# A change to a kernel

A Trainium2 kernel in Tile for eight cores. Each change is traced through the code before it is run; then its result is given, and at the end why.

## The inputs

From the reference program:

~~~python
kernel_name = 'mk_adaln_ffn_d1_seqx_r4_b1276e'
~~~

The reference program's inputs, by name, type and shape, before any split over the cores:

~~~text
x: bfloat16 [4, 512, 512]
fside_BxSxS_0: bfloat16 [4, 512, 512]
cond_512: bfloat16 [4, 128]
L0_cond_w: bfloat16 [512]
L0_cond_u: bfloat16 [512]
L0_ffn_gate_w: bfloat16 [32, 512]
L0_ffn_bias_corr: bfloat16 [32]
L0_ffn_up_w: bfloat16 [32, 256, 512]
L0_ffn_down_w: bfloat16 [32, 512, 256]
L0_ffn_shared_up_w: bfloat16 [1024, 512]
L0_ffn_shared_down_w: bfloat16 [512, 1024]
~~~

## The kernel

This version passes the check below.

~~~python
import numpy as np
from concourse import mybir
import concourse.bass as bass
from concourse.libnrt import ArmIdentity, get_dma_mask_from_physical
A = mybir.AluOpType
AF = mybir.ActivationFunctionType
BF = mybir.dt.bfloat16
F16 = mybir.dt.float16
F32 = mybir.dt.float32
I32 = mybir.dt.int32
ALL = [list(range(8))]
CORES = ("core_a", "core_b", "hbm")
LN_FLOOR = float(np.log(1e-8))
NT = 2048
DUMP = NT + 1
def input_shard_spec():
    return {
        "x": (("core_a", "core_b"), "hbm", None),
        "fside_BxSxS_0": (("core_a", "core_b"), None, None),
        "cond_512": (("core_a", "core_b"), None),
        "L0_ffn_up_w": (CORES, None, None),
        "L0_ffn_down_w": (CORES, None, None),
    }
def _consts():
    p = np.arange(128)
    ident = np.eye(128)
    notlater = -(p[:, None] >= p[None, :]).astype(np.float64)
    cb = np.concatenate([ident, notlater, np.ones((128, 128))], 1)
    hi = np.arange(32).repeat(4)[None].repeat(128, 0)
    lo = np.arange(8).repeat(4)[None].repeat(128, 0)
    tok = (np.arange(16)[None, :, None] * 128 + p[:, None, None] + 1).repeat(4, 2).reshape(128, 64)
    sel = np.zeros((128, 4, 128))
    for g in range(4):
        sel[p, g, g * 32 + p // 4] = 1
    blk = np.zeros((128, 16, 4))
    blk[p, :, p % 4] = 1
    ch = np.concatenate([hi, lo, sel.reshape(128, 512), blk.reshape(128, 64), tok], 1)
    tiny = -(np.arange(32) + 1) * 1e-30
    reset = np.ones((4, 16))
    reset[:, 0] = 0
    dump = DUMP + p[:, None] + 128 * (np.arange(8) // 4)[None, :]
    cf = np.concatenate([tiny[None].repeat(128, 0), reset.reshape(1, 64).repeat(128, 0), dump], 1)
    half = np.zeros((2, 128, 258))
    half[0, :, :256] = np.arange(256)
    half[1, :, :256] = 255 - np.arange(256)
    half[1, :, 256] = 1
    half[0, :, 257] = 1
    return cb, ch, cf, half
def kernel(tc, ins, outs):
    nc = tc.nc
    out = outs[0]
    pa_of = {arm.logical: arm.pa for arm in (ArmIdentity(k, n=128) for k in range(128))}
    ins = {k: v[tuple(slice(None) for _ in v.shape)] for k, v in ins.items()}
    cb_np, ch_np, cf_np, half_np = _consts()
    cb_d = nc.inline_tensor(cb_np.astype(mybir.dt.np(BF)), name="cb")
    ch_d = nc.inline_tensor(ch_np.astype(np.float16), name="ch")
    cf_d = nc.inline_tensor(cf_np.astype(np.float32), name="cf")
    half_d = nc.inline_tensor(half_np.astype(mybir.dt.np(BF)), name="halfc")
    x, fs, cond = ins["x"], ins["fside_BxSxS_0"], ins["cond_512"]
    w_i, u_i = ins["L0_cond_w"], ins["L0_cond_u"]
    gate, bias = ins["L0_ffn_gate_w"], ins["L0_ffn_bias_corr"]
    up_w, dn_w = ins["L0_ffn_up_w"], ins["L0_ffn_down_w"]
    sup, sdn = ins["L0_ffn_shared_up_w"], ins["L0_ffn_shared_down_w"]
    PE, ACT, DVE, POOL = (
        mybir.EngineType.PE, mybir.EngineType.Activation, mybir.EngineType.DVE, mybir.EngineType.Pool,
    )
    with (
        tc.sbuf_pool(name="sb", bufs=1) as sb,
        tc.psum_pool(name="ps", bufs=1) as ps,
        tc.tile_pool(name="dr", bufs=1, space=bass.MemoryType.DRAM) as dr,
        tc.manual_schedule(engines={PE, ACT, DVE, POOL, mybir.EngineType.SP}),
    ):
        nc.scalar.preload_act_table_set("natural_log_exp_and_others")
        pid = nc.sync.partition_id()
        hsel = nc.sync.snap(pid % 2)
        fo = sb.tile([128, 2, 512], BF, name="fo")
        fm = sb.tile([128, 2, 512], BF, name="fm")
        xs = sb.tile([128, 2, 512], BF, name="xs")
        hc = sb.tile([128, 258], BF, name="hc")
        flag = sb.tile([128, 2], F32, name="flag")
        cb = sb.tile([128, 384], BF, name="cb_s")
        ch = sb.tile([128, 736], F16, name="ch_s")
        val = sb.tile([128, 2, 64], F16, name="val")
        cf = sb.tile([128, 104], F32, name="cf_s")
        cond_b = sb.tile([128, 128], BF, name="cond_b")
        wu = sb.tile([8, 128], BF, name="wu")
        gw = sb.tile([32, 512], BF, name="gw")
        bias_b = sb.tile([128, 32], BF, name="bias_b")
        nc.scalar.dma_start(out=cond_b[:], in_=cond.to_broadcast([128, 128]))
        nc.scalar.dma_start(out=wu[0:4, :], in_=w_i.rearrange("(c p) -> c p", p=128))
        nc.scalar.dma_start(out=cb[:], in_=cb_d[:, :])
        nc.sync.dma_start(
            out=fo[:], in_=fs[0, bass.ds((1 - hsel) * 256, 256), :].rearrange("(a p) d -> p a d", p=128)
        )
        nc.sync.dma_start(out=hc[:], in_=half_d[bass.ds(hsel, 1), :, :].rearrange("o p f -> (o p) f"))
        nc.sync.dma_start(
            out=fm[:], in_=fs[0, bass.ds(hsel * 256, 256), :].rearrange("(a p) d -> p a d", p=128)
        )
        nc.sync.dma_start(out=xs[:], in_=x[0].rearrange("(a p) d -> p a d", p=128))
        nc.gpsimd.dma_start(out=wu[4:8, :], in_=u_i.rearrange("(c p) -> c p", p=128))
        nc.sync.dma_start(out=gw[:], in_=gate[:, :])
        nc.sync.dma_start(out=bias_b[:], in_=bias.unsqueeze(0).to_broadcast([128, 32]))
        ident, nlater, ones_b = cb[:, 0:128], cb[:, 128:256], cb[:, 256:384]
        sup_n = sb.tile([128, 8, 512], BF, name="sup_n")
        sdn_n = sb.tile([128, 4, 1024], BF, name="sdn_n")
        up_n = [sb.tile([128, 2, 512], BF, name=f"up_n{e}") for e in range(4)]
        dn_n = [sb.tile([128, 4, 256], BF, name=f"dn_n{e}") for e in range(4)]
        nc.sync.dma_start(out=sup_n[:], in_=sup[:, :].rearrange("(a p) d -> p a d", p=128))
        for e in range(4):
            nc.sync.dma_start(out=up_n[e][:], in_=up_w[e].rearrange("(a p) d -> p a d", p=128))
            nc.sync.dma_start(out=dn_n[e][:], in_=dn_w[e].rearrange("(a p) d -> p a d", p=128))
        nc.sync.dma_start(out=cf[:], in_=cf_d[:, :])
        nc.sync.dma_start(out=ch[:], in_=ch_d[:, 0:736])
        nc.sync.dma_start(out=val[:, 0, :], in_=ch_d[:, 736:800])
        yd = dr.tile([NT + 1 + 256, 512], BF, name="yd")
        parts = [dr.tile([NT + 1 + 256, 512], BF, name=f"part{g}") for g in range(2)]
        zer = sb.tile([128, 2, 512], BF, name="zer")
        wrm = sb.tile([128, 256], BF, name="wrm")
        nc.vector.memset(wrm[:], 0.0)
        w_ps = ps.tile([128, 256], F32, name="w_ps", tag="tr", bufs=2)
        for q in range(12):
            nc.tensor.matmul(w_ps[:], lhsT=wrm[:, 0:128], rhs=wrm[:], start=True, stop=True)
        nc.gpsimd.memset(zer[:], 0.0)
        nc.sync.dma_start(out=yd[DUMP : DUMP + 256, :].rearrange("(a p) d -> p a d", p=128), in_=zer[:])
        def clear(eng, g, q):
            r0 = 1 + 256 * q
            eng.dma_start(out=parts[g][r0 : r0 + 256, :].rearrange("(a p) d -> p a d", p=128), in_=zer[:])
        nc.sync.dma_start(out=sdn_n[:], in_=sdn[:, :].rearrange("(a p) d -> p a d", p=128))
        for q in range(7):
            clear(nc.sync, 0, q)
        s0 = sb.tile([128, 4], F32, name="s0")
        tfv = sb.tile([128, 1], F32, name="tfv")
        mixv = sb.tile([128, 2], F32, name="mixv")
        lmix = sb.tile([128, 2], F32, name="lmix")
        ewc = sb.tile([128, 4], F32, name="ewc")
        ucol = sb.tile([128, 4], F32, name="ucol")
        c30 = sb.tile([128, 1], F32, name="c30")
        nc.vector.memset(c30[:], 30.0)
        lndc = sb.tile([128, 4], F32, name="lndc")
        dcol = sb.tile([128, 4], F32, name="dcol")
        nc.vector.reduce_sum(out=s0[:, 0:1], in_=cond_b[:], axis=mybir.AxisListType.X)
        nc.vector.tensor_scalar(out=s0[:, 1:2], in0=s0[:, 0:1], scalar1=-1.0, scalar2=80.0, op0=A.mult, op1=A.min)
        nc.scalar.activation(s0[:, 2:3], s0[:, 1:2], AF.Exp)
        wu_ps = ps.tile([128, 8], BF, name="wu_ps", tag="sm")
        nc.tensor.transpose(wu_ps[:], wu[:], ident[0:8, 0:8])
        nc.scalar.activation(ewc[:], wu_ps[:, 0:4], AF.Exp)
        for q in range(4):
            nc.tensor.matmul(w_ps[:], lhsT=wrm[:, 0:128], rhs=wrm[:], start=True, stop=True)
        nc.vector.tensor_scalar(out=s0[:, 3:4], in0=s0[:, 2:3], scalar1=1.0, scalar2=None, op0=A.add)
        nc.vector.reciprocal(tfv[:], s0[:, 3:4])
        nc.vector.tensor_scalar(out=mixv[:, 0:1], in0=tfv[:], scalar1=0.5, scalar2=0.5, op0=A.mult, op1=A.add)
        nc.vector.tensor_scalar(out=mixv[:, 1:2], in0=tfv[:], scalar1=0.2, scalar2=0.8, op0=A.mult, op1=A.add)
        nc.scalar.activation(lmix[:], mixv[:], AF.Ln)
        nc.vector.tensor_scalar(out=ucol[:], in0=wu_ps[:, 4:8], scalar1=-1.0, scalar2=30.0, op0=A.mult, op1=A.add)
        nc.vector.tensor_scalar(out=lndc[:], in0=ewc[:], scalar1=-1.0, scalar2=lmix[:, 0:1], op0=A.mult, op1=A.add)
        nc.vector.tensor_scalar(out=lndc[:], in0=lndc[:], scalar1=-1e4, scalar2=None, op0=A.max)
        nc.scalar.activation(dcol[:], lndc[:], AF.Exp)
        jl = sb.tile([128, 4, 256], F32, name="jl")
        def d_jl(c, eng):
            eng.tensor_scalar(out=jl[:, c, :], in0=hc[:, 0:256], scalar1=lndc[:, c : c + 1], scalar2=None, op0=A.mult)
        nc.vector.tensor_copy(out=flag[:], in_=hc[:, 256:258])
        d_jl(0, nc.vector)
        fill = [w_ps]
        def keep_warm(n):
            for q in range(n):
                nc.tensor.matmul(fill[0][:], lhsT=wrm[:, 0:128], rhs=wrm[:], start=True, stop=True)
        idf = sb.tile([128, 128], F32, name="idf")
        ko_ps = ps.tile([128, 4, 256], BF, name="ko_ps", tag="tr", bufs=2)
        km_ps = ps.tile([128, 4, 256], BF, name="km_ps", tag="st", bufs=3)
        k_ps = ps.tile([128, 4, 256], BF, name="k_ps", tag="st", bufs=3)
        x_ps = ps.tile([128, 4, 256], BF, name="x_ps", tag="st", bufs=3)
        kmn = sb.tile([128, 2, 512], BF, name="kmn")
        xcl = sb.tile([128, 2, 512], BF, name="xcl")
        def flip(dst, src):
            for c in range(4):
                for a in range(2):
                    nc.tensor.transpose(
                        dst[:, c, a * 128 : a * 128 + 128], src[:, a, c * 128 : c * 128 + 128], ident
                    )
        flip(ko_ps, fo)
        arg = sb.tile([128, 4, 256], F32, name="arg")
        pw = sb.tile([128, 4, 256], F32, name="pw")
        car = sb.tile([128, 4, 2], F32, name="car")
        carF = sb.tile([128, 4, 2], F32, name="carF")
        fb = sb.tile([128, 2, 4, 2, 256], F32, name="fb", tag="b16b")
        fw, bw = fb[:, 0], fb[:, 1]
        so = sb.tile([128, 2, 4, 2, 256], F32, name="so", tag="b16c")
        src, own = so[:, 0], so[:, 1]
        work = sb.tile([128, 2, 4, 256], F32, name="work")
        lsg, eu = work[:, 0], work[:, 1]
        zz = sb.tile([128, 4, 256], F32, name="zz")
        y32 = sb.tile([128, 4, 256], F32, name="y32")
        y16 = sb.tile([128, 4, 256], BF, name="y16")
        kc = sb.tile([128, 4, 256], BF, name="kc")
        gT = sb.tile([128, 4, 32], F32, name="gT")
        def d_arg(c):
            nc.vector.scalar_tensor_tensor(arg[:, c, :], ko_ps[:, c, :], 30.0, jl[:, c, :], A.min, A.add)
            nc.scalar.activation(pw[:, c, :], arg[:, c, :], AF.Exp, accum_out=car[:, c, 1:2])
        def d_car(c0, n=2):
            for c in range(c0, c0 + n):
                nc.vector.scalar_tensor_tensor(
                    arg[:, c, :], pw[:, c, :], 1.0, ko_ps[:, c, :], A.mult, A.mult, accum_out=car[:, c, 0:1]
                )
            cs = slice(c0, c0 + n)
            nc.vector.tensor_scalar(out=carF[:, cs], in0=car[:, cs], scalar1=flag[:, 0:1], scalar2=None, op0=A.mult)
            nc.vector.scalar_tensor_tensor(
                bw[:, cs, :, 255], car[:, cs], flag[:, 1:2], dcol[:, cs].unsqueeze(2).to_broadcast([128, n, 2]),
                A.mult, A.mult,
            )
        def a_src(c0, n=2):
            cs = slice(c0, c0 + n)
            nc.scalar.activation(src[:, cs, 1, :], km_ps[:, cs, :], AF.Exp)
        def a_kc(c0):
            nc.scalar.copy(kc[:, c0 : c0 + 2, :], k_ps[:, c0 : c0 + 2, :])
        def a_eu(c):
            nc.scalar.activation(eu[:, c, :], k_ps[:, c, :], AF.Relu, scale=-1.0, bias=ucol[:, c : c + 1])
            nc.scalar.activation(eu[:, c, :], eu[:, c, :], AF.Exp, scale=-1.0, bias=c30[:])
        def a_lsg(c0):
            cs = slice(c0, c0 + 2)
            nc.scalar.activation(lsg[:, cs], x_ps[:, cs], AF.Exp, scale=-1.0)
            nc.scalar.activation(lsg[:, cs], lsg[:, cs], AF.Ln, bias=1.0)
        def p_src(c):
            nc.gpsimd.tensor_tensor(out=src[:, c, 0, :], in0=src[:, c, 1, :], in1=kc[:, c, :], op=A.mult)
        def p_own(c):
            nc.gpsimd.tensor_tensor(out=own[:, c, 0, :], in0=eu[:, c, :], in1=kc[:, c, :], op=A.mult)
        def p_add(c, n):
            other = eu[:, c, :] if n else own[:, c, 0, :]
            nc.gpsimd.tensor_tensor(out=own[:, c, n, :], in0=other, in1=fw[:, c, n, :], op=A.add)
        def scan_f(c, n):
            nc.vector.tensor_tensor_scan(
                fw[:, c, n, :], dcol[:, c : c + 1].to_broadcast([128, 256]), src[:, c, n, :], carF[:, c, n : n + 1],
                A.mult, A.add,
            )
        def scan_b(c, n):
            nc.vector.tensor_tensor_scan(
                bw[:, c, n, 254::-1], src[:, c, n, 255:0:-1], dcol[:, c : c + 1].to_broadcast([128, 255]),
                bw[:, c, n, 255:256], A.add, A.mult,
            )
        sums = {}
        def add_up(c, n):
            t = ps.tile([128, 256], F32, name=f"sum{n}", tag=f"acc{n}")
            sums[c, n] = t
            terms = (own, bw)
            for q, term in enumerate(terms):
                nc.tensor.matmul(t[:], lhsT=idf[:], rhs=term[:, c, n, :], start=(q == 0), stop=(q == len(terms) - 1))
        lg_ps = ps.tile([128, 2, 32], F32, name="lg_ps", tag="sm")
        yst = {}
        def d_zz(c):
            nc.vector.scalar_tensor_tensor(zz[:, c, :], arg[:, c, :], LN_FLOOR, lsg[:, c, :], A.max, A.add)
            nc.scalar.activation(zz[:, c, :], zz[:, c, :], AF.Exp, scale=-1.0, bias=lmix[:, 1:2])
        def d_y(c, total=None):
            total = sums[c, 0][:] if total is None else total
            nc.vector.tensor_tensor(out=y32[:, c, :], in0=total, in1=zz[:, c, :], op=A.mult)
            for a in range(2):
                nc.tensor.matmul(
                    lg_ps[:, a, :], lhsT=y32[:, c, a * 128 : a * 128 + 128], rhs=gT[:, c, :],
                    start=(c == 0 and a == 0), stop=(c == 3 and a == 1), skip_group_check=True,
                )
            nc.scalar.copy(y16[:, c, :], y32[:, c, :])
        def y_flip(c):
            if c == 0:
                yst[0] = ps.tile([128, 2, 512], BF, name="y_ps", tag="st", bufs=3)
            for a in range(2):
                nc.tensor.transpose(
                    yst[0][:, a, c * 128 : c * 128 + 128], y16[:, c, a * 128 : a * 128 + 128], ident
                )
        supT = sb.tile([128, 4, 1024], BF, name="supT")
        sdnT = sb.tile([128, 8, 512], BF, name="sdnT")
        upT = [sb.tile([128, 4, 256], BF, name=f"upT{e}") for e in range(4)]
        dnT = [sb.tile([128, 2, 512], BF, name=f"dnT{e}") for e in range(4)]
        def evict(eng, dst, tp):
            if eng is nc.scalar:
                nc.scalar.copy(dst, tp)
            else:
                nc.vector.tensor_copy(out=dst, in_=tp)
        def w_sup(c):
            tp = ps.tile([128, 1024], BF, name="tp", tag="tr", bufs=2)
            for q in range(8):
                nc.tensor.transpose(tp[:, q * 128 : q * 128 + 128], sup_n[:, q, c * 128 : c * 128 + 128], ident)
            return tp
        def w_sup_out(c, tp, eng=nc.scalar):
            evict(eng, supT[:, c, :], tp[:])
        def w_sdn(q2, eng=nc.scalar):
            tp = ps.tile([128, 2, 512], BF, name="tp", tag="tr", bufs=2)
            for q in range(2):
                for c in range(4):
                    hq = 2 * q2 + q
                    nc.tensor.transpose(
                        tp[:, q, c * 128 : c * 128 + 128], sdn_n[:, c, hq * 128 : hq * 128 + 128], ident
                    )
            evict(eng, sdnT[:, 2 * q2 : 2 * q2 + 2, :], tp[:])
        def w_up(e, eng=nc.scalar):
            tp = ps.tile([128, 4, 256], BF, name="tp", tag="tr", bufs=2)
            for c in range(4):
                for h in range(2):
                    nc.tensor.transpose(
                        tp[:, c, h * 128 : h * 128 + 128], up_n[e][:, h, c * 128 : c * 128 + 128], ident
                    )
            evict(eng, upT[e][:], tp[:])
        def w_dn(e, eng=nc.scalar):
            tp = ps.tile([128, 2, 512], BF, name="tp", tag="tr", bufs=2)
            for h in range(2):
                for c in range(4):
                    nc.tensor.transpose(
                        tp[:, h, c * 128 : c * 128 + 128], dn_n[e][:, c, h * 128 : h * 128 + 128], ident
                    )
            evict(eng, dnT[e][:], tp[:])
        keep_warm(3)
        d_arg(0)
        nc.vector.tensor_scalar(out=kmn[:], in0=fm[:], scalar1=30.0, scalar2=None, op0=A.min)
        flip(km_ps, kmn)
        d_jl(1, nc.vector)
        d_arg(1)
        flip(k_ps, fm)
        nc.gpsimd.tensor_copy(out=idf[:], in_=ident)
        d_jl(2, nc.gpsimd)
        d_jl(3, nc.gpsimd)
        d_car(0, 1)
        a_src(0, 1)
        a_kc(0)
        a_src(1, 1)
        a_eu(0)
        a_eu(1)
        p_src(0)
        p_own(0)
        scan_f(0, 1)
        p_add(0, 1)
        p_src(1)
        nc.vector.tensor_scalar(out=xcl[:], in0=xs[:], scalar1=-80.0, scalar2=None, op0=A.max)
        keep_warm(6)
        flip(x_ps, xcl)
        keep_warm(8)
        g_ps = ps.tile([128, 4, 32], BF, name="g_ps", tag="tr", bufs=2)
        for c in range(4):
            nc.tensor.transpose(g_ps[:, c, :], gw[:, c * 128 : c * 128 + 128], ident[0:32, 0:32])
        scan_b(0, 1)
        d_car(1, 1)
        d_arg(2)
        d_arg(3)
        add_up(0, 1)
        a_lsg(0)
        nc.scalar.copy(gT[:], g_ps[:])
        a_src(2)
        scan_f(0, 0)
        p_add(0, 0)
        p_own(1)
        scan_b(0, 0)
        add_up(0, 0)
        nc.scalar.activation(arg[:, 0, :], sums[0, 1][:], AF.Ln)
        a_kc(2)
        a_eu(2)
        d_car(2)
        fill[0] = ps.tile([128, 256], F32, name="f_ps", tag="tr", bufs=2)
        keep_warm(4)
        tps = {}
        for c in range(1, 4):
            scan_f(c, 1)
            p_add(c, 1)
            if c == 1:
                p_src(2)
            scan_b(c, 1)
            d_zz(c - 1)
            if c == 1:
                a_eu(3)
                a_lsg(2)
            add_up(c, 1)
            if c > 1:
                tps[c - 2] = w_sup(c - 2)
                y_flip(c - 2)
                w_sup_out(c - 2, tps[c - 2])
            scan_f(c, 0)
            if c < 3:
                p_add(c, 0)
                p_own(c + 1)
            if c < 2:
                p_src(c + 2)
            nc.scalar.activation(arg[:, c, :], sums[c, 1][:], AF.Ln)
            if c < 3:
                keep_warm(2)
            d_y(c - 1)
            scan_b(c, 0)
            if c < 3:
                add_up(c, 0)
        nc.vector.tensor_tensor(out=own[:, 3, 0, :], in0=own[:, 3, 0, :], in1=fw[:, 3, 0, :], op=A.add)
        d_zz(3)
        y_flip(2)
        tps[2] = w_sup(2)
        nc.vector.tensor_tensor(out=own[:, 3, 0, :], in0=own[:, 3, 0, :], in1=bw[:, 3, 0, :], op=A.add)
        keep_warm(2)
        d_y(3, own[:, 3, 0, :])
        w_sup_out(2, tps[2])
        y_flip(3)
        ysend = sb.tile([128, 2, 512], BF, name="ysend")
        ydv = yd[1 : NT + 1, :].rearrange("(r a p) d -> p r a d", r=8, a=2)
        wall = sb.tile([128, 8, 2, 4], F32, name="wall")
        wsend = sb.tile([128, 8, 2, 4], F32, name="wsend")
        r1 = sb.tile([128, 2, 32], F32, name="r1")
        sc = sb.tile([128, 2, 32], F32, name="sc")
        scc = sb.tile([128, 2, 8, 4], F32, name="scc")
        nc.vector.tensor_scalar(out=r1[:], in0=lg_ps[:], scalar1=-1.0, scalar2=80.0, op0=A.mult, op1=A.min)
        nc.vector.tensor_copy(out=ysend[:, 0, :], in_=yst[0][:, 0, :])
        nc.scalar.activation(r1[:], r1[:], AF.Exp)
        nc.scalar.activation(r1[:], r1[:], AF.Ln, bias=1.0)
        nc.scalar.activation(sc[:], r1[:], AF.Exp, scale=-1.0)
        nc.scalar.copy(ysend[:, 1, :], yst[0][:, 1, :])
        nc.vector.tensor_tensor(
            out=scc[:].rearrange("p a g q -> p a (g q)"), in0=sc[:],
            in1=bias_b[:].unsqueeze(1).to_broadcast([128, 2, 32]), op=A.add,
        )
        hi = sb.tile([128, 16, 2], F32, name="hi")
        pr = sb.tile([128, 16, 2], F32, name="pr")
        g1 = sb.tile([128, 16], F32, name="g1")
        g2 = sb.tile([128, 16], F32, name="g2")
        gs = sb.tile([128, 2, 8], F32, name="gs")
        sv = scc[:].rearrange("p a g (h z) -> p (a g) h z", z=2)
        nc.vector.tensor_tensor(out=hi[:], in0=sv[:, :, :, 0], in1=sv[:, :, :, 1], op=A.max)
        nc.vector.tensor_tensor(out=pr[:], in0=sv[:, :, :, 0], in1=sv[:, :, :, 1], op=A.add)
        nc.vector.tensor_tensor(out=g1[:], in0=hi[:, :, 0], in1=hi[:, :, 1], op=A.add)
        nc.vector.tensor_tensor(out=g2[:], in0=pr[:, :, 0], in1=pr[:, :, 1], op=A.max)
        nc.vector.tensor_tensor(out=gs[:].rearrange("p a g -> p (a g)"), in0=g1[:], in1=g2[:], op=A.max)
        mx = sb.tile([128, 2, 8], F32, name="mx")
        gm = sb.tile([128, 2, 8], F32, name="gm")
        mk = sb.tile([128, 2, 32], F32, name="mk")
        for a in range(2):
            nc.vector.max(mx[:, a, :], gs[:, a, :])
        nc.vector.tensor_tensor(out=gm[:], in0=gs[:], in1=mx[:, :, 3:4].to_broadcast([128, 2, 8]), op=A.is_ge)
        nc.vector.tensor_tensor(
            out=mk[:].rearrange("p a (g q) -> p (a g) q", q=4), in0=scc[:].rearrange("p a g q -> p (a g) q"),
            in1=gm[:].rearrange("p a g -> p (a g)").unsqueeze(2).to_broadcast([128, 16, 4]), op=A.mult,
        )
        nc.vector.tensor_tensor(
            out=mk[:], in0=mk[:], in1=cf[:, 0:32].unsqueeze(1).to_broadcast([128, 2, 32]), op=A.add
        )
        mx2 = sb.tile([128, 2, 8], F32, name="mx2")
        wt = sb.tile([128, 2, 32], F32, name="wt")
        wsum = sb.tile([128, 2], F32, name="wsum")
        for a in range(2):
            nc.vector.max(mx2[:, a, :], mk[:, a, :])
        for a in range(2):
            nc.vector.scalar_tensor_tensor(
                wt[:, a, :], mk[:, a, :], mx2[:, a, 3:4], sc[:, a, :], A.is_ge, A.mult, accum_out=wsum[:, a : a + 1]
            )
        nc.vector.tensor_scalar(out=wsum[:], in0=wsum[:], scalar1=1e-20, scalar2=None, op0=A.add)
        nc.vector.reciprocal(wsum[:], wsum[:])
        for a in range(2):
            nc.vector.tensor_scalar(
                out=wsend[:, :, a, :], in0=wt[:, a, :].rearrange("p (s e) -> p s e", e=4),
                scalar1=wsum[:, a : a + 1], scalar2=2.5, op0=A.mult, op1=A.mult,
            )
        hsh = sb.tile([128, 8, 256], BF, name="hsh")
        def s_up(q2):
            h_ps = ps.tile([128, 2, 256], F32, name="h_ps", tag="st", bufs=3)
            for q in range(2):
                hq = 2 * q2 + q
                for c in range(4):
                    nc.tensor.matmul(
                        h_ps[:, q, :], lhsT=supT[:, c, hq * 128 : hq * 128 + 128], rhs=y16[:, c, :],
                        start=(c == 0), stop=(c == 3),
                    )
            hr = sb.tile([128, 2, 256], BF, name="hr", bufs=2)
            nc.scalar.activation(hr[:], h_ps[:], AF.Relu)
            nc.gpsimd.tensor_tensor(out=hsh[:, 2 * q2 : 2 * q2 + 2, :], in0=hr[:], in1=hr[:], op=A.mult)
        ccx = tc.collective(replica_groups=ALL, shared_outs=[yd[:], wall[:]], sems=2)
        with ccx as cc:
            incy = 0
            incy += cc.remote_dma_broadcast_einops(
                ydv[:, :, 0, :], ysend[:, 0, :], remote_sem=cc.sems[0], repeat="R p d -> S p R d"
            )
            w_sup_out(3, w_sup(3))
            w_up(0)
            s_up(0)
            incw = cc.remote_dma_broadcast_einops(
                wall[:].rearrange("p r a e -> p r (a e)"), wsend[:].rearrange("p s a e -> p s (a e)"),
                remote_sem=cc.sems[1], rearrange="R p S f -> S p R f",
            )
            incy += cc.remote_dma_broadcast_einops(
                ydv[:, :, 1, :], ysend[:, 1, :], remote_sem=cc.sems[0], repeat="R p d -> S p R d"
            )
            cc.wait_inc(cc.sems[1], incw, acquire=[wall[:]])
            cc.wait_inc(cc.sems[0], incy, acquire=[yd[:]])
        w_dn(0)
        s_up(1)
        w_up(1, nc.vector)
        s_up(2)
        w_dn(1)
        wv = wall[:].rearrange("p r a e -> p (r a) e")
        wT = wall[:].rearrange("p r a e -> p e (r a)")
        mb = sb.tile([128, 4, 16], BF, name="mb")
        pb = sb.tile([128, 4, 16], BF, name="pb")
        un = sb.tile([128, 4, 16], F32, name="un")
        nc.vector.tensor_scalar(out=mb[:], in0=wT, scalar1=0.0, scalar2=None, op0=A.is_gt)
        nc.vector.tensor_tensor_scan(
            pb[:].rearrange("p e i -> p (e i)"), cf[:, 32:96], mb[:].rearrange("p e i -> p (e i)"), 0.0, A.mult, A.add
        )
        nc.scalar.copy(val[:, 1, :], wv.rearrange("p i e -> p (i e)"))
        nc.vector.tensor_scalar(out=un[:], in0=wT, scalar1=0.0, scalar2=1024.0, op0=A.is_le, op1=A.mult)
        pos_ps = ps.tile([128, 4, 16], F32, name="pos_ps", tag="sm")
        nc.tensor.matmul(pos_ps[:], lhsT=nlater, rhs=mb[:], start=True, stop=False)
        nc.tensor.matmul(pos_ps[:], lhsT=ones_b, rhs=pb[:], start=False, stop=True)
        nc.vector.memset(zer[:, 0, 0:2], 0.0)
        clear(nc.scalar, 0, 7)
        clear(nc.scalar, 0, 8)
        s_up(3)
        clear(nc.scalar, 1, 0)
        w_up(2)
        clear(nc.scalar, 1, 1)
        w_dn(2)
        clear(nc.scalar, 1, 2)
        clear(nc.scalar, 1, 3)
        posi = sb.tile([128, 16, 4], I32, name="posi")
        ab = sb.tile([128, 2, 64], I32, name="ab")
        ah = sb.tile([128, 2, 64], F16, name="ah")
        nc.vector.tensor_tensor(out=posi[:].rearrange("p i e -> p e i"), in0=pos_ps[:], in1=un[:], op=A.add)
        pf = posi[:].rearrange("p i e -> p (i e)")
        nc.vector.tensor_scalar(out=ab[:, 1, :], in0=pf, scalar1=7, scalar2=None, op0=A.bitwise_and)
        nc.vector.tensor_scalar(out=ab[:, 0, :], in0=pf, scalar1=3, scalar2=None, op0=A.arith_shift_right)
        nc.vector.tensor_copy(out=ah[:], in_=ab[:])
        oa = sb.tile([128, 16, 32, 4], F16, name="oa")
        ob = sb.tile([128, 16, 8, 4], F16, name="ob")
        rb = sb.tile([128, 2, 16, 8, 4], F16, name="rb")
        nc.vector.tensor_tensor(
            out=ob[:], in0=ah[:, 1, :].rearrange("p (i e) -> p i e", e=4).unsqueeze(2).to_broadcast([128, 16, 8, 4]),
            in1=ch[:, 128:160].rearrange("p (b e) -> p b e", e=4).unsqueeze(1).to_broadcast([128, 16, 8, 4]),
            op=A.is_equal,
        )
        def one_hot_a(i0, n):
            nc.vector.tensor_tensor(
                out=oa[:, i0 : i0 + n],
                in0=ah[:, 0, 4 * i0 : 4 * (i0 + n)].rearrange("p (i e) -> p i e", e=4).unsqueeze(2).to_broadcast([128, n, 32, 4]),
                in1=ch[:, 0:128].rearrange("p (a e) -> p a e", e=4).unsqueeze(1).to_broadcast([128, n, 32, 4]),
                op=A.is_equal,
            )
        def weigh(s, eng):
            eng.tensor_tensor(
                out=rb[:, s], in0=ob[:],
                in1=val[:, s, :].rearrange("p (i e) -> p i e", e=4).unsqueeze(2).to_broadcast([128, 16, 8, 4]),
                op=A.mult,
            )
        tm = sb.tile([128, 2, 2, 4, 4], F16, name="tm")
        def compact(s):
            t_ps = ps.tile([128, 32], F32, name="t_ps", tag=("sm", "acc0")[s])
            for i in range(16):
                nc.tensor.matmul(
                    t_ps[:], lhsT=oa[:, i].rearrange("p a e -> p (a e)"), rhs=rb[:, s, i].rearrange("p b e -> p (b e)"),
                    start=(i == 0), stop=(i == 15),
                )
            nc.vector.tensor_tensor(
                out=tm[:, s].rearrange("p h l e -> p (h l e)"), in0=t_ps[:], in1=ch[:, 672:704], op=A.mult
            )
            i_ps = ps.tile([128, 8], F32, name="i_ps", tag=("sm", "acc0")[s])
            for g in range(4):
                nc.tensor.matmul(
                    i_ps[:], lhsT=ch[:, 160 + 128 * g : 288 + 128 * g],
                    rhs=tm[:, s, :, g, :], start=(g == 0), stop=(g == 3),
                )
            return i_ps
        weigh(0, nc.vector)
        weigh(1, nc.gpsimd)
        one_hot_a(0, 8)
        one_hot_a(8, 8)
        i_ps = compact(0)
        emp = sb.tile([128, 8], F32, name="emp")
        idx = sb.tile([128, 8], I32, name="idx")
        wsl = sb.tile([128, 8], F32, name="wsl")
        nc.vector.scalar_tensor_tensor(emp[:], i_ps[:], 0.0, cf[:, 96:104], A.is_equal, A.mult)
        nc.vector.tensor_tensor(out=idx[:], in0=i_ps[:], in1=emp[:], op=A.add)
        nc.vector.tensor_copy(out=wsl[:], in_=compact(1)[:])
        w_up(3)
        clear(nc.scalar, 1, 4)
        clear(nc.scalar, 1, 5)
        w_dn(3, nc.vector)
        w_sdn(0)
        clear(nc.scalar, 1, 6)
        clear(nc.scalar, 1, 7)
        w_sdn(1, nc.vector)
        clear(nc.scalar, 1, 8)
        acc = {}
        def s_down(a, hqs):
            if a not in acc:
                acc[a] = ps.tile([128, 512], F32, name=f"acc{a}", tag=f"acc{a}")
            for hq in hqs:
                nc.tensor.matmul(
                    acc[a][:], lhsT=hsh[:, hq, a * 128 : a * 128 + 128], rhs=sdnT[:, hq, :],
                    start=(hq == 0), stop=False,
                )
            if 7 in hqs:
                nc.tensor.matmul(acc[a][:], lhsT=ident, rhs=xs[:, a, :], start=False, stop=True)
        xe, xeT, he = {}, {}, {}
        SYNC = mybir.DependencyInfo(mybir.DependencyClass.Sync, mybir.DependencyReason.DATA)
        def gather(j):
            xe[j] = sb.tile([128, 512], BF, name="xe", bufs=8)
            nc.gpsimd.indirect_dma_start(
                out=xe[j][:], out_offset=None, in_=yd[:],
                in_offset=bass.IndirectOffsetOnAxis(ap=idx[:, j : j + 1], axis=0),
            )
        def e_flip(j):
            xt_ps = ps.tile([128, 4, 128], BF, name="xt_ps", tag="tr", bufs=2)
            xeT[j] = sb.tile([128, 4, 128], BF, name="xeT", bufs=3)
            for c in range(4):
                nc.tensor.transpose(xt_ps[:, c, :], xe[j][:, c * 128 : c * 128 + 128], ident)
            nc.vector.tensor_copy(out=xeT[j][:], in_=xt_ps[:])
        def e_up(j):
            e = j % 4
            he[j] = sb.tile([128, 2, 128], BF, name="he", bufs=3)
            hr = sb.tile([128, 2, 128], BF, name="hr2", bufs=2)
            h_ps = ps.tile([128, 2, 128], F32, name="h_ps", tag="st", bufs=3)
            for q in range(2):
                for c in range(4):
                    nc.tensor.matmul(
                        h_ps[:, q, :], lhsT=upT[e][:, c, q * 128 : q * 128 + 128], rhs=xeT[j][:, c, :],
                        start=(q == 0 and c == 0), stop=(q == 1 and c == 3), skip_group_check=True,
                    )
            nc.scalar.activation(hr[:], h_ps[:], AF.Relu)
            nc.vector.tensor_tensor(out=he[j][:], in0=hr[:], in1=hr[:], op=A.mult)
        sc_in = {}
        def e_down(j):
            o_ps = ps.tile([128, 512], F32, name="o_ps", tag="st", bufs=3)
            for q in range(2):
                nc.tensor.matmul(
                    o_ps[:], lhsT=he[j][:, q, :], rhs=dnT[j % 4][:, q, :], start=(q == 0), stop=(q == 1)
                )
            sc_in[j] = sb.tile([128, 512], BF, name="ye", bufs=8)
            nc.scalar.activation(sc_in[j][:], o_ps[:], AF.Copy, scale=wsl[:, j : j + 1])
        prev = [[], []]
        def scatter(e, h):
            g = e % 2
            it = nc.gpsimd.indirect_dma_start(
                out=parts[g][:], out_offset=bass.IndirectOffsetOnAxis(ap=idx[:, e + 4 * h : e + 4 * h + 1], axis=0),
                in_=sc_in[e + 4 * h][:], in_offset=None, compute_op=A.add,
            ).ins
            if h:
                tc.declare_no_dep(it, halves[0], reason="disjoint rows")
                halves.append(it)
            else:
                halves[:] = [it]
            for before in prev[g]:
                tc.add_manual_dep(it, before.name, SYNC, reason="sums of two experts")
            if h:
                prev[g] = list(halves)
        halves = []
        seq = (0, 4, 1, 5, 2, 6, 3, 7)
        for j in seq[:6]:
            gather(j)
        rcv = [sb.tile([128, 2, 2, 8, 256], BF, name=f"rcv{g}", tag=("b16b", "b16c")[g]) for g in range(2)]
        pv = [t[1 : NT + 1, :].rearrange("(s a p) (z d) -> a z p s d", s=8, a=2, z=2) for t in parts]
        fin = sb.tile([128, 2, 2, 256], BF, name="fin")
        allf = sb.tile([128, 2, 2, 8, 256], BF, name="allf")
        ov = out.rearrange("b (h a p) (z d) -> a z p (b h) d", h=2, a=2, z=2)
        pieces = [(a, z) for z in range(2) for a in range(2)]
        def send_back(cc, g):
            for n, (a, z) in enumerate(pieces):
                inc = cc.remote_dma_broadcast_einops(
                    rcv[g][:, a, z], pv[g][a, z], remote_sem=cc.sems[4 * g + n], rearrange="R p S d -> S p R d"
                )
                for before in prev[g]:
                    tc.add_manual_dep(cc.last_trigger.ins, before.name, SYNC, reason="last sums")
                cc.wait_inc(cc.sems[4 * g + n], inc, acquire=[rcv[g][:, a, z]])
        def add_back(g, a, z):
            for r in range(8):
                nc.tensor.matmul(
                    acc[a][:, z * 256 : z * 256 + 256], lhsT=ident, rhs=rcv[g][:, a, z, r, :], start=False,
                    stop=(r == 7), skip_group_check=True,
                )
        e_flip(seq[0])
        e_flip(seq[1])
        e_up(seq[0])
        e_up(seq[1])
        e_down(seq[0])
        e_flip(seq[2])
        e_down(seq[1])
        scatter(0, 0)
        scatter(0, 1)
        gather(3)
        gather(7)
        e_flip(seq[3])
        e_up(seq[2])
        for n in range(3, 8):
            if n + 1 < 8:
                e_flip(seq[n + 1])
            e_up(seq[n])
            e_down(seq[n - 1])
            if n == 4:
                scatter(1, 0)
                scatter(1, 1)
            elif n == 6:
                scatter(2, 0)
                scatter(2, 1)
            if n == 6:
                w_sdn(2)
        e_down(seq[7])
        w_sdn(3, nc.vector)
        s_down(0, range(8))
        s_down(1, range(8))
        with tc.collective(replica_groups=ALL, shared_outs=[rcv[0][:], rcv[1][:], allf[:]], shared_ins=[], sems=12) as cc:
            scatter(3, 0)
            send_back(cc, 0)
            scatter(3, 1)
            send_back(cc, 1)
            fill[0] = ps.tile([128, 256], F32, name="f2_ps", tag="tr", bufs=2)
            for a, z in pieces:
                keep_warm(3)
                add_back(0, a, z)
            keep_warm(6)
            for n, (a, z) in enumerate(pieces):
                add_back(1, a, z)
                if a == 0:
                    nc.scalar.copy(fin[:, a, z, :], acc[a][:, z * 256 : z * 256 + 256])
                else:
                    nc.vector.tensor_copy(out=fin[:, a, z, :], in_=acc[a][:, z * 256 : z * 256 + 256])
                for arm in tc.SwitchCoreId([POOL], n=128):
                    rank = arm.logical % 8
                    first = pa_of[arm.logical - rank]
                    mask = get_dma_mask_from_physical(arm.pa.phys, first.phys)
                    if rank:
                        cc.remote_dma(
                            allf[:, a, z, rank, :], fin[:, a, z, :], remote_sem=cc.sems[8 + n], pid=first.pnc,
                            routing_id=first.rid, dma_engine_mask=mask,
                        )
            for arm in tc.SwitchCoreId([POOL, mybir.EngineType.SP], n=128):
                rank = arm.logical % 8
                first = pa_of[arm.logical - rank]
                if rank == 0:
                    chip = [pa_of[arm.logical + r].phys for r in range(1, 8)]
                    inc = sum(get_dma_mask_from_physical(q, first.phys).bit_count() for q in chip)
                    for n, (a, z) in enumerate(pieces):
                        nc.sync.dma_start(out=ov[a, z][:, 0], in_=fin[:, a, z, :])
                        cc.wait_inc(cc.sems[8 + n], inc, acquire=[allf[:, a, z]])
                        nc.sync.dma_start(out=ov[a, z][:, 1:8], in_=allf[:, a, z, 1:8])
~~~

## The check

Each version is built for the chip and then run in the instruction-level simulator with its race detector on. The run must end, and the outputs must be finite and agree with the reference within bounds. A version can fail by a data race, a semaphore race, a deadlock, NaN or inf, wrong values, a read of memory that it has not written, or a refusal by the build. The simulator fills memory that was never written with NaN and refuses most reads of bytes that still belong to an earlier tile. Tile gives a tile its slot at its first write; tiles of one tag take their slots in the order in which the code first writes them, while other ready work may be reordered; a deadlock over slots is found when the kernel is built.

## Change 1, to the kernel above

~~~diff
--- before.py
+++ after.py
@@ -113,7 +113,7 @@
         nc.sync.dma_start(out=ch[:], in_=ch_d[:, 0:736])
         nc.sync.dma_start(out=val[:, 0, :], in_=ch_d[:, 736:800])
         yd = dr.tile([NT + 1 + 256, 512], BF, name="yd")
-        parts = [dr.tile([NT + 1 + 256, 512], BF, name=f"part{g}") for g in range(2)]
+        part = dr.tile([NT + 1 + 256, 512], BF, name="part")
         zer = sb.tile([128, 2, 512], BF, name="zer")
         wrm = sb.tile([128, 256], BF, name="wrm")
         nc.vector.memset(wrm[:], 0.0)
@@ -122,12 +122,12 @@
             nc.tensor.matmul(w_ps[:], lhsT=wrm[:, 0:128], rhs=wrm[:], start=True, stop=True)
         nc.gpsimd.memset(zer[:], 0.0)
         nc.sync.dma_start(out=yd[DUMP : DUMP + 256, :].rearrange("(a p) d -> p a d", p=128), in_=zer[:])
-        def clear(eng, g, q):
+        def clear(q):
             r0 = 1 + 256 * q
-            eng.dma_start(out=parts[g][r0 : r0 + 256, :].rearrange("(a p) d -> p a d", p=128), in_=zer[:])
+            nc.sync.dma_start(out=part[r0 : r0 + 256, :].rearrange("(a p) d -> p a d", p=128), in_=zer[:])
         nc.sync.dma_start(out=sdn_n[:], in_=sdn[:, :].rearrange("(a p) d -> p a d", p=128))
         for q in range(7):
-            clear(nc.sync, 0, q)
+            clear(q)
         s0 = sb.tile([128, 4], F32, name="s0")
         tfv = sb.tile([128, 1], F32, name="tfv")
         mixv = sb.tile([128, 2], F32, name="mixv")
@@ -196,11 +196,14 @@
         def d_arg(c):
             nc.vector.scalar_tensor_tensor(arg[:, c, :], ko_ps[:, c, :], 30.0, jl[:, c, :], A.min, A.add)
             nc.scalar.activation(pw[:, c, :], arg[:, c, :], AF.Exp, accum_out=car[:, c, 1:2])
-        def d_car(c0, n=2):
-            for c in range(c0, c0 + n):
-                nc.vector.scalar_tensor_tensor(
-                    arg[:, c, :], pw[:, c, :], 1.0, ko_ps[:, c, :], A.mult, A.mult, accum_out=car[:, c, 0:1]
-                )
+        def d_car_sum(c):
+            nc.vector.scalar_tensor_tensor(
+                arg[:, c, :], pw[:, c, :], 1.0, ko_ps[:, c, :], A.mult, A.mult, accum_out=car[:, c, 0:1]
+            )
+        def d_car(c0, n=2, summed=False):
+            if not summed:
+                for c in range(c0, c0 + n):
+                    d_car_sum(c)
             cs = slice(c0, c0 + n)
             nc.vector.tensor_scalar(out=carF[:, cs], in0=car[:, cs], scalar1=flag[:, 0:1], scalar2=None, op0=A.mult)
             nc.vector.scalar_tensor_tensor(
@@ -334,8 +337,9 @@
         for c in range(4):
             nc.tensor.transpose(g_ps[:, c, :], gw[:, c * 128 : c * 128 + 128], ident[0:32, 0:32])
         scan_b(0, 1)
-        d_car(1, 1)
+        d_car_sum(1)
         d_arg(2)
+        d_car(1, 1, True)
         d_arg(3)
         add_up(0, 1)
         a_lsg(0)
@@ -367,7 +371,6 @@
             if c > 1:
                 tps[c - 2] = w_sup(c - 2)
                 y_flip(c - 2)
-                w_sup_out(c - 2, tps[c - 2])
             scan_f(c, 0)
             if c < 3:
                 p_add(c, 0)
@@ -378,6 +381,8 @@
             if c < 3:
                 keep_warm(2)
             d_y(c - 1)
+            if c == 2:
+                w_sup_out(0, tps[0])
             scan_b(c, 0)
             if c < 3:
                 add_up(c, 0)
@@ -388,7 +393,6 @@
         nc.vector.tensor_tensor(out=own[:, 3, 0, :], in0=own[:, 3, 0, :], in1=bw[:, 3, 0, :], op=A.add)
         keep_warm(2)
         d_y(3, own[:, 3, 0, :])
-        w_sup_out(2, tps[2])
         y_flip(3)
         ysend = sb.tile([128, 2, 512], BF, name="ysend")
         ydv = yd[1 : NT + 1, :].rearrange("(r a p) d -> p r a d", r=8, a=2)
@@ -466,6 +470,8 @@
             incy += cc.remote_dma_broadcast_einops(
                 ydv[:, :, 0, :], ysend[:, 0, :], remote_sem=cc.sems[0], repeat="R p d -> S p R d"
             )
+            w_sup_out(1, tps[1])
+            w_sup_out(2, tps[2])
             w_sup_out(3, w_sup(3))
             w_up(0)
             s_up(0)
@@ -480,7 +486,7 @@
             cc.wait_inc(cc.sems[0], incy, acquire=[yd[:]])
         w_dn(0)
         s_up(1)
-        w_up(1, nc.vector)
+        w_up(1)
         s_up(2)
         w_dn(1)
         wv = wall[:].rearrange("p r a e -> p (r a) e")
@@ -498,15 +504,11 @@
         nc.tensor.matmul(pos_ps[:], lhsT=nlater, rhs=mb[:], start=True, stop=False)
         nc.tensor.matmul(pos_ps[:], lhsT=ones_b, rhs=pb[:], start=False, stop=True)
         nc.vector.memset(zer[:, 0, 0:2], 0.0)
-        clear(nc.scalar, 0, 7)
-        clear(nc.scalar, 0, 8)
+        clear(7)
+        clear(8)
         s_up(3)
-        clear(nc.scalar, 1, 0)
         w_up(2)
-        clear(nc.scalar, 1, 1)
         w_dn(2)
-        clear(nc.scalar, 1, 2)
-        clear(nc.scalar, 1, 3)
         posi = sb.tile([128, 16, 4], I32, name="posi")
         ab = sb.tile([128, 2, 64], I32, name="ab")
         ah = sb.tile([128, 2, 64], F16, name="ah")
@@ -566,14 +568,9 @@
         nc.vector.tensor_tensor(out=idx[:], in0=i_ps[:], in1=emp[:], op=A.add)
         nc.vector.tensor_copy(out=wsl[:], in_=compact(1)[:])
         w_up(3)
-        clear(nc.scalar, 1, 4)
-        clear(nc.scalar, 1, 5)
         w_dn(3, nc.vector)
         w_sdn(0)
-        clear(nc.scalar, 1, 6)
-        clear(nc.scalar, 1, 7)
         w_sdn(1, nc.vector)
-        clear(nc.scalar, 1, 8)
         acc = {}
         def s_down(a, hqs):
             if a not in acc:
@@ -621,46 +618,29 @@
                 )
             sc_in[j] = sb.tile([128, 512], BF, name="ye", bufs=8)
             nc.scalar.activation(sc_in[j][:], o_ps[:], AF.Copy, scale=wsl[:, j : j + 1])
-        prev = [[], []]
-        def scatter(e, h):
-            g = e % 2
-            it = nc.gpsimd.indirect_dma_start(
-                out=parts[g][:], out_offset=bass.IndirectOffsetOnAxis(ap=idx[:, e + 4 * h : e + 4 * h + 1], axis=0),
-                in_=sc_in[e + 4 * h][:], in_offset=None, compute_op=A.add,
-            ).ins
-            if h:
-                tc.declare_no_dep(it, halves[0], reason="disjoint rows")
-                halves.append(it)
-            else:
-                halves[:] = [it]
-            for before in prev[g]:
-                tc.add_manual_dep(it, before.name, SYNC, reason="sums of two experts")
-            if h:
-                prev[g] = list(halves)
-        halves = []
+        prev = []
+        def scatter(e):
+            insts = []
+            for j in (e, e + 4):
+                it = nc.gpsimd.indirect_dma_start(
+                    out=part[:], out_offset=bass.IndirectOffsetOnAxis(ap=idx[:, j : j + 1], axis=0),
+                    in_=sc_in[j][:], in_offset=None, compute_op=A.add,
+                )
+                insts.append(it.ins)
+            tc.declare_no_dep(insts[1], insts[0], reason="disjoint rows")
+            for it in insts:
+                for before in prev:
+                    tc.add_manual_dep(it, before.name, SYNC, reason="sums of two experts")
+            prev[:] = insts
         seq = (0, 4, 1, 5, 2, 6, 3, 7)
         for j in seq[:6]:
             gather(j)
-        rcv = [sb.tile([128, 2, 2, 8, 256], BF, name=f"rcv{g}", tag=("b16b", "b16c")[g]) for g in range(2)]
-        pv = [t[1 : NT + 1, :].rearrange("(s a p) (z d) -> a z p s d", s=8, a=2, z=2) for t in parts]
+        rcv = sb.tile([128, 2, 2, 8, 256], BF, name="rcv", tag="b16b")
+        pv = part[1 : NT + 1, :].rearrange("(s a p) (z d) -> a z p s d", s=8, a=2, z=2)
         fin = sb.tile([128, 2, 2, 256], BF, name="fin")
         allf = sb.tile([128, 2, 2, 8, 256], BF, name="allf")
         ov = out.rearrange("b (h a p) (z d) -> a z p (b h) d", h=2, a=2, z=2)
         pieces = [(a, z) for z in range(2) for a in range(2)]
-        def send_back(cc, g):
-            for n, (a, z) in enumerate(pieces):
-                inc = cc.remote_dma_broadcast_einops(
-                    rcv[g][:, a, z], pv[g][a, z], remote_sem=cc.sems[4 * g + n], rearrange="R p S d -> S p R d"
-                )
-                for before in prev[g]:
-                    tc.add_manual_dep(cc.last_trigger.ins, before.name, SYNC, reason="last sums")
-                cc.wait_inc(cc.sems[4 * g + n], inc, acquire=[rcv[g][:, a, z]])
-        def add_back(g, a, z):
-            for r in range(8):
-                nc.tensor.matmul(
-                    acc[a][:, z * 256 : z * 256 + 256], lhsT=ident, rhs=rcv[g][:, a, z, r, :], start=False,
-                    stop=(r == 7), skip_group_check=True,
-                )
         e_flip(seq[0])
         e_flip(seq[1])
         e_up(seq[0])
@@ -668,8 +648,7 @@
         e_down(seq[0])
         e_flip(seq[2])
         e_down(seq[1])
-        scatter(0, 0)
-        scatter(0, 1)
+        scatter(0)
         gather(3)
         gather(7)
         e_flip(seq[3])
@@ -679,30 +658,31 @@
                 e_flip(seq[n + 1])
             e_up(seq[n])
             e_down(seq[n - 1])
-            if n == 4:
-                scatter(1, 0)
-                scatter(1, 1)
-            elif n == 6:
-                scatter(2, 0)
-                scatter(2, 1)
-            if n == 6:
+            if n in (4, 6):
+                scatter(n // 2 - 1)
+            if n == 7:
                 w_sdn(2)
         e_down(seq[7])
+        scatter(3)
         w_sdn(3, nc.vector)
         s_down(0, range(8))
         s_down(1, range(8))
-        with tc.collective(replica_groups=ALL, shared_outs=[rcv[0][:], rcv[1][:], allf[:]], shared_ins=[], sems=12) as cc:
-            scatter(3, 0)
-            send_back(cc, 0)
-            scatter(3, 1)
-            send_back(cc, 1)
-            fill[0] = ps.tile([128, 256], F32, name="f2_ps", tag="tr", bufs=2)
-            for a, z in pieces:
-                keep_warm(3)
-                add_back(0, a, z)
-            keep_warm(6)
+        fill[0] = ps.tile([128, 256], F32, name="f2_ps", tag="tr", bufs=2)
+        keep_warm(14)
+        with tc.collective(replica_groups=ALL, shared_outs=[rcv[:], allf[:]], shared_ins=[], sems=8) as cc:
             for n, (a, z) in enumerate(pieces):
-                add_back(1, a, z)
+                inc = cc.remote_dma_broadcast_einops(
+                    rcv[:, a, z], pv[a, z], remote_sem=cc.sems[n], rearrange="R p S d -> S p R d"
+                )
+                for before in prev:
+                    tc.add_manual_dep(cc.last_trigger.ins, before.name, SYNC, reason="last sums")
+                cc.wait_inc(cc.sems[n], inc, acquire=[rcv[:, a, z]])
+            for n, (a, z) in enumerate(pieces):
+                for r in range(8):
+                    nc.tensor.matmul(
+                        acc[a][:, z * 256 : z * 256 + 256], lhsT=ident, rhs=rcv[:, a, z, r, :], start=False,
+                        stop=(r == 7), skip_group_check=True,
+                    )
                 if a == 0:
                     nc.scalar.copy(fin[:, a, z, :], acc[a][:, z * 256 : z * 256 + 256])
                 else:
@@ -713,7 +693,7 @@
                     mask = get_dma_mask_from_physical(arm.pa.phys, first.phys)
                     if rank:
                         cc.remote_dma(
-                            allf[:, a, z, rank, :], fin[:, a, z, :], remote_sem=cc.sems[8 + n], pid=first.pnc,
+                            allf[:, a, z, rank, :], fin[:, a, z, :], remote_sem=cc.sems[4 + n], pid=first.pnc,
                             routing_id=first.rid, dma_engine_mask=mask,
                         )
             for arm in tc.SwitchCoreId([POOL, mybir.EngineType.SP], n=128):
@@ -724,5 +704,5 @@
                     inc = sum(get_dma_mask_from_physical(q, first.phys).bit_count() for q in chip)
                     for n, (a, z) in enumerate(pieces):
                         nc.sync.dma_start(out=ov[a, z][:, 0], in_=fin[:, a, z, :])
-                        cc.wait_inc(cc.sems[8 + n], inc, acquire=[allf[:, a, z]])
+                        cc.wait_inc(cc.sems[4 + n], inc, acquire=[allf[:, a, z]])
                         nc.sync.dma_start(out=ov[a, z][:, 1:8], in_=allf[:, a, z, 1:8])
~~~

### Trace

**Step 1. The hunks in order.**
- `parts` (two DRAM tiles) becomes one `part`. `clear(q)` always uses `nc.sync` and writes rows `1+256q` onward.
- `d_car_sum` is split off from `d_car`. `d_car_sum(1)` now precedes `d_arg(2)`, and `d_car(1, 1, True)` follows it.
- In the `c` loop, `w_sup_out(c - 2, ...)` is removed. `w_sup_out(0, tps[0])` comes after `d_y(1)` at `c == 2`. This touches tag `tr` (bufs=2) and `supT`.
- After the loop, `w_sup_out(2, tps[2])` is removed. Inside the first collective, `w_sup_out(1, ...)` and `w_sup_out(2, ...)` are added before `w_sup_out(3, w_sup(3))`.
- `w_up(1)` moves its eviction from DVE to ACT.
- Clears 7 and 8 go to SP, and the nine clears of part 1 vanish.
- `scatter(e)` issues both halves, with manual edges to the previous expert's pair.
- `rcv` becomes one tile on tag `b16b`; `b16c` keeps only `so`.
- `w_sdn(2)` moves to `n == 7`. `scatter(3)` comes before the collective, as do `f2_ps` and `keep_warm(14)`.
- The last collective has 8 semaphores: 0..3 for pieces, 4..7 for the final send.

**Step 2. `part` and the clears.** Are all rows that the scatters add to and the send reads written first? `clear` runs for q = 0..6 early and q = 7, 8 later. q=0 covers rows 1..256, q=4 covers 1025..1280, q=8 covers 2049..2304. The dump rows start at `DUMP` = 2049 and span 256, which is exactly q=8. The read `part[1 : NT + 1]` covers 1..2048, which is q = 0..7. `zer` is rewritten by `nc.vector.memset(zer[:, 0, 0:2], 0.0)` between q=6 and q=7, with the same zeros, and tracked as a write after reads. Every row has its writer.

**Step 3. The `d_car` split.** Does `d_car(1, 1, True)` read `car[:, 1]` complete? `car[:, 1, 1:2]` comes from `d_arg(1)`'s Exp, and `car[:, 1, 0:1]` from `d_car_sum(1)`, both traced earlier. `d_arg(2)` between them writes `arg[:, 2]`, `pw[:, 2]` and `car[:, 2, 1:2]`, which are other columns. `scan_f(1, 1)` reads `carF[:, 1]` later, in the loop. `d_car(2)` passes no `summed`, so it still sums c = 2 and 3. Nothing is lost there.

**Step 4. Tag `tr` up to the loop.** The tag has two slots; first writes come in code order. `w_ps` takes slot 0 and `ko_ps` slot 1. `g_ps` comes third: the last use of `w_ps` is `keep_warm(8)` just before it, so slot 0 goes to `g_ps`. `f_ps` is fourth, first written by `keep_warm(4)`. Before it in the code, `nc.scalar.copy(gT[:], g_ps[:])` is the last reader of `g_ps`, and `d_car(2)` is the last reader of `ko_ps`. Both slots can come free. So `f_ps` holds one slot, call it F, and the other, call it T, is available.

How long does `f_ps` live? `fill[0]` is `f_ps` until `f2_ps` replaces it near the end. `keep_warm(2)` runs at c = 1 and c = 2 (`if c < 3`), and again after the loop, in these lines:
`tps[2] = w_sup(2)` ... `keep_warm(2)` / `d_y(3, own[:, 3, 0, :])`.
So F is occupied until a TensorE instruction that stands after `w_sup(2)`.

**Step 5. `tps` by trips.**
- c = 1: `c > 1` is false, so no tile is taken.
- c = 2: `tps[0] = w_sup(0)` writes slot T. After `d_y(1)`, `w_sup_out(0, tps[0])` reads it on ACT.
- c = 3: `tps[1] = w_sup(1)` needs a slot. F is held by `f_ps`; T frees once `w_sup_out(0)` has run. That copy stands earlier in ACT order. Does it depend on anything behind `w_sup(1)` on TensorE? It needs only `w_sup(0)`, and what stands ahead of it on ACT (`d_zz(1)`, Ln of `sums[2, 1]`, the `y16` copy of `d_y(1)`) rests on TensorE work of c = 2 or before. So `w_sup(1)` gets T.
- After the loop: `tps[2] = w_sup(2)` needs a slot. F is still held, since `keep_warm(2)` follows. T is held by `tps[1]`, whose only reader is now `w_sup_out(1, tps[1])` inside the first collective.

**Step 6. Can `w_sup_out(1)` run before `w_sup(2)`?** PE, ACT, DVE and POOL are listed in `tc.manual_schedule(engines=...)`, so the printed code is taken as their queue order; its implementation is not shown. The ACT order between the loop and `w_sup_out(1)` contains:
`nc.scalar.activation(r1[:], r1[:], AF.Exp)`, two further activations, and `nc.scalar.copy(ysend[:, 1, :], yst[0][:, 1, :])`.
The Exp reads `r1`, written by DVE from `lg_ps`. `lg_ps` is finished by the matmuls of `d_y(3, ...)` on TensorE, with `stop=(c == 3 and a == 1)`. The copy reads `yst[0]`, finished by `y_flip(3)`, also on TensorE.

Both stand after `w_sup(2)` in TensorE order. The Trainium skill's TensorE page says that only LDWEIGHTS may be pulled ahead and that MATMULs stay in program order; a transpose is a MATMUL. The PSUM page calls the ScalarE queue strict FIFO. So neither engine's queue lets the later instruction overtake.

The cycle is: transposes of `w_sup(2)` wait for the release of `tps[1]`; that is `w_sup_out(1)` on ACT; it stands behind the Exp of `r1`; that needs the DVE read of `lg_ps`; that needs `d_y(3)`'s matmuls, behind `w_sup(2)` on TensorE.

**Step 7. Is there another home for `tps[2]`?** Can `tr` have a third slot? Every tile of the tag says `bufs=2`. The PSUM tags are `tr` 2, `st` 3, `sm` 1, `acc0` 1 and `acc1` 1, which is 8 banks, all there are. Can F free earlier? Only if no `f_ps` write stood after `w_sup(2)`, but `keep_warm(2)` does. Before the change, `w_sup_out(1)` stood inside the c = 3 trip, ahead of `w_sup(2)`, so T was free; the removed line was what released it. The suspicion holds.

**Step 8. Remaining places, briefly.** `rcv` is 2·2·8·256·2 = 16384 bytes per partition, and `fb` is 2·4·2·256·4 = 16384, so the shared slot fits. Scatters of successive experts carry Sync edges through `prev`, and the two halves hit disjoint rows. The triggers carry edges from `prev`, then both of expert 3's. Each of semaphores 0..7 has one use. `w_sdn(2)` at n = 7 and `w_sdn(3)` precede `s_down`. None of these adds an earlier failure.

**Step 9. Weighing.** The one fault found is the slot cycle on tag `tr` at `w_sup(2)`. It does not depend on timing: queue orders and two slots fix it. It would be met while slots are given out during the build, before any simulated value exists. The forecast is a deadlock.

Verdict before the run: it deadlocks (chance of passing: 4 in 100).

### Result

The version deadlocked.

~~~text
concourse.bass_interp.DeadlockException: Deadlock detected!
Tile tp_450 (needed by I-451, InstMatmult from kernel.py::282) is waiting for a slot of tag 'tr' of pool 'ps' (bufs=2); all of that tag's slots are held by f_ps_351, tp_427.
If the tiles on a line above must be live at the same time, raise bufs= for their tag or give some of them another tag.
Core 0, ins I-452, InstMatmult from kernel.py::282 deadlocked waiting for instruction I-451, InstMatmult from kernel.py::282 to start in instruction I-452
Core 0, ins I-453, InstMatmult from kernel.py::282 deadlocked waiting for instruction I-452, InstMatmult from kernel.py::282 to start in instruction I-453
Core 0, ins I-455, InstMatmult from kernel.py::282 deadlocked waiting for instruction I-454, InstMatmult from kernels/tile_own_b
~~~

## Trying a fix

Steps 5 to 7 found this cycle. `tp_450`, first written by I-451, is likely the tile of `w_sup(2)`; `f_ps_351` and `tp_427`, likely `tps[1]`, hold both `tr` slots. The late `w_sup_out(1, tps[1])` must return to the c = 3 trip. The message's last line is cut.

~~~diff
--- before.py
+++ after.py
@@ -382,6 +382,6 @@
                 keep_warm(2)
             d_y(c - 1)
-            if c == 2:
-                w_sup_out(0, tps[0])
+            if c > 1:
+                w_sup_out(c - 2, tps[c - 2])
             scan_b(c, 0)
             if c < 3:
@@ -471,5 +471,4 @@
                 ydv[:, :, 0, :], ysend[:, 0, :], remote_sem=cc.sems[0], repeat="R p d -> S p R d"
             )
-            w_sup_out(1, tps[1])
             w_sup_out(2, tps[2])
             w_sup_out(3, w_sup(3))
~~~

At c = 3 the copy after `d_y(2)` needs only TensorE work ahead of `w_sup(2)`, so it frees the slot. After `keep_warm(2)` the slot of `f_ps` serves `w_sup(3)`, and `w_sup_out(2)` frees the other for `w_up(0)`. The patch adds no tile or semaphore. The main risk is a fault that the deadlock hid, in the single `part` with its paired scatters or in the last collective; their edges and sizes look sound. Chance of passing: 88 in 100.

The patched version passed the check.

The pass confirms that returning the copy of `tps[1]` to the c = 3 trip breaks the slot cycle, and that no hidden fault stops the check; the patched version was not run on a chip. The patch cures the fault, and gives up one deferral of the change, the copy's place in the collective. Moving `keep_warm(2)` ahead of `tps[2] = w_sup(2)` would free the other slot instead, so "must return" above is too strong; no run tested that.

## Why change 1 failed

The deciding rule: a third live tile cannot enter a tag of two slots until an earlier tile's accesses are done. The two slots come from `bufs=2` in the code; the in-order matmuls and the strict FIFO of ScalarE come from the Trainium skill's TensorE and PSUM pages.

Before the change, the copy of `tps[1]` stood in the c = 3 trip, ahead of all ACT work that needs `d_y(3, ...)` or `y_flip(3)`. That order protected the slot.

On a chip. The build stops while the instructions are being ordered, so no program exists and nothing reaches a chip.

The trace in hindsight. The forecast before the run was right, and by the real cause. Steps 4 to 7 decided it, and they hold: the warm-up tile kept live by a later `keep_warm(2)`, the copy moved behind ScalarE work that needs matmuls queued after `w_sup(2)`, and no third slot.

Step 6 took the printed order under `tc.manual_schedule` as the queue order, with the implementation not shown; the deadlock and the pass agree with that reading. Step 8 named no second fault, and the patched version passed with the `part`, `rcv` and semaphore edits as they are.

To carry over. When a PSUM tile's evicting copy is moved later, list the live tiles of its tag at each following first write, including a warm-up tile that later matmuls still write. If no other slot comes free and `tc.manual_schedule` fixes the order of both engines, check that the copy does not stand, on its engine, behind work that needs the waiting matmul or anything queued after that matmul on TensorE.
